# A change to a kernel

A Trainium2 kernel in raw Bass. Each change is traced through the code before it is run; then its result is given, and at the end why.

## The inputs

The reference program's inputs, by name, type and shape:

~~~text
x: float32 [32, 96, 48, 48]
L0_conv_in_proj_w: float32 [96, 96]
L0_conv_in_proj_b: float32 [96]
L0_conv_skip_w: float32 [1, 1, 5]
L0_conv_skip_b: float32 [1]
L0_conv_conv2d_w: float32 [96, 1, 3, 3]
L0_conv_conv2d_b: float32 [96]
L0_conv_local_w: float32 [96, 1, 3, 3]
L0_conv_local_b: float32 [96]
L0_conv_bn_gamma: float32 [96]
L0_conv_bn_beta: float32 [96]
L0_conv_x_proj_w: float32 [2, 38, 96]
L0_conv_dt_projs_w: float32 [2, 96, 6]
L0_conv_dt_projs_b: float32 [2, 96]
L0_conv_A_logs: float32 [192, 16]
L0_conv_Ds: float32 [192]
L0_conv_norm_gamma: float32 [96]
L0_conv_norm_beta: float32 [96]
L0_conv_out_proj_w: float32 [96, 96]
L0_conv_out_proj_b: float32 [96]
L0_ffn_W1: float32 [384, 96]
L0_ffn_b1: float32 [384]
L0_ffn_W2: float32 [96, 384]
L0_ffn_b2: float32 [96]
L1_conv_weight: float32 [96, 96, 3, 3]
L1_conv_bias: float32 [96]
L1_conv_offset_w: float32 [18, 96, 3, 3]
L1_conv_offset_b: float32 [18]
L1_conv_mask_w: float32 [9, 96, 3, 3]
L1_conv_mask_b: float32 [9]
L1_ffn_W1: float32 [384, 96]
L1_ffn_b1: float32 [384]
L1_ffn_W2: float32 [96, 384]
L1_ffn_b2: float32 [96]
~~~

## The kernel

This version passes the check below. Parts that the changes do not touch are left out, as marked.

~~~python
import numpy as np
import concourse.bass as bass
from concourse import mybir
from contextlib import ExitStack
F32 = mybir.dt.float32
BF16 = mybir.dt.bfloat16
F16 = mybir.dt.float16
FP8 = mybir.dt.float8e5
I32 = mybir.dt.int32
ALU = mybir.AluOpType
ACT = mybir.ActivationFunctionType
AX = mybir.AxisListType
IMAGES, C, H, W = 32, 96, 48, 48
L = H * W
PH, PW = H + 2, W + 2
CH = 8 * W
NCH = L // CH
P = 128
NT = L // P
K, N, DTR = 2, 16, 6
SC = 2 * CH
NSC = L // SC
HID = 4 * C
NHID = HID // P
TAPS = 9
# ... lines 26 to 59 left out
def build_program(nc, I, out, B=IMAGES):
    with ExitStack() as top:
        def sbt(ctx, name, shape, dt=F32):
            return ctx.enter_context(nc.sbuf_tensor(name, shape, dt))
        def sems(ctx, *names):
            got = {n: ctx.enter_context(nc.semaphore(n)) for n in names}
            return got
        ps = top.enter_context(nc.psum_tensor("ps", [P, 8, 512], F32))
        sorted_dram = nc.dram_tensor("sorted_rows", [L, C], F32, kind="Internal").ap()
        yrows_dram = nc.dram_tensor("scan_rows", [L, C], F32, kind="Internal").ap()
        local_dram = nc.dram_tensor("local_all", [B, C, L], F32, kind="Internal").ap()
        c_dram = nc.dram_tensor("c_rows", [2, N, SC], F32, kind="Internal").ap()
        mamba_dram = nc.dram_tensor("mamba_all", [B, C, L], F32, kind="Internal").ap()
        tables = [nc.dram_tensor(f"corners_{i}", [PH * PW, CORNERS * C], F32, kind="Internal").ap() for i in range(2)]
        sb = lambda name, shape, dt=F32: sbt(top, name, shape, dt)
        ident = sb("ident", [P, P])
        centring = sb("centring", [C, C])
        mean = sb("mean", [C, C])
        eps6 = sb("eps6", [P, 1])
# ... lines 79 to 88 left out
        zsum = sb("zsum", [C, B])
# ... lines 90 to 99 left out
        w_conv = first("w_conv", [C + 1, TAPS, C])
        w_local = first("w_local", [C, TAPS, C])
        a_neg = first("a_neg", [P, K, NG, CG])
        before = first("before", [P, P])
        ones = first("ones", [P, P])
        COL = {n: i for i, n in enumerate(
            ["conv_b", "local_b", "bn_g", "bn_b", "dt_b0", "dt_b1", "ds0", "ds1", "n_g", "n_b", "out_b", "skip_b",
             "def_b", "ds"])}
        col = {n: cols[:, i:i + 1] for n, i in COL.items()}
# ... lines 109 to 111 left out
        def clear(own, dma_sems):
            nc.all_engine_barrier()
            with nc.Block() as block:
                @block.sync
                def _(sp):
# ... lines 117 to 119 left out
                def _(pe):
# ... lines 121 to 123 left out
                def _(act):
# ... lines 125 to 127 left out
                def _(dve):
# ... lines 129 to 131 left out
                def _(pool):
# ... lines 133 to 136 left out
        with ExitStack() as ctx:
# ... lines 138 to 157 left out
            with nc.Block() as block:
                @block.sync
                def _(sp):
# ... lines 161 to 166 left out
                def _(pe):
# ... lines 168 to 176 left out
                def _(act):
# ... lines 178 to 195 left out
                def _(dve):
# ... lines 197 to 210 left out
                    dve.tensor_tensor(col["ds"], col["ds0"], col["ds1"], ALU.add)
# ... lines 212 to 217 left out
                        dve.tensor_copy(b1q[i][:], b1h[i][:])
                        dve.tensor_copy(b2q[i][:], b2h[i][:])
# ... lines 220 to 227 stand in the diff
                     "s_abs", "s_exp", "s_one", "s_err", "s_soft", "s_log", "s_relu", "s_sum", "s_dtx",
                     *[f"s_dtr{g}" for g in range(CG)], *[f"s_dxr{g}" for g in range(CG)],
                     *[f"s_crep{i}" for i in range(CRING)],
                     "s_breps", "s_decay", "s_carried", "s_drive", "s_scanned", "s_weighted",
                     "s_added", "s_y", "s_yturned", "s_yrows", "s_ystored",
                     "e_gather", "e_sq", "e_var", "e_root", "e_inv", "e_norm", "e_back", "e_out", "e_saved", "r_kept")
            dma = [S["o_scatter"], S["e_gather"]]
            own = [s for s in S.values() if s not in dma]
            weights = dict(ident=ident, centring=centring, mean=mean, ones=ones, before=before, w_conv=w_conv,
                           w_local=w_local, w_bc=w_bc, w_dt=w_dt, pick=pick, sel=sel, col=col, a_neg=a_neg, eps5=eps5,
                           eps6=eps6, zsum=zsum, stats=stats)
            dram = dict(x=I["x"], sorted=sorted_dram, yrows=yrows_dram, local=local_dram,
                        mamba=mamba_dram, c=c_dram)
            with ExitStack() as ctx:
                F = sems(top, "f_border")
                with nc.Block() as block:
                    @block.sync
                    def _(sp):
# ... lines 246 to 248 left out
                    def _(dve):
# ... lines 250 to 267 left out
        with ExitStack() as ctx:
# ... lines 269 to 275 left out
            with nc.Block() as block:
                @block.vector
                def _(dve):
# ... lines 279 to 297 left out
                def _(act):
# ... lines 299 to 305 left out
                def _(pe):
# ... lines 307 to 310 left out
        with ExitStack() as loop:
# ... lines 312 to 326 left out
            with ExitStack() as ctx:
                Z = sems(top, "z_set", "z_done")
                zero_rows = sbt(ctx, "zero_rows", [PH, CORNERS * C])
                with nc.Block() as block:
                    @block.vector
                    def _(dve):
# ... lines 333 to 338 left out
                    def _(sp):
# ... lines 340 to 356 left out
            dram = dict(x=I["x"], local=local_dram, mamba=mamba_dram, tables=tables, out=out)
# ... lines 358 to 368 left out
Q = K * NSC
NG, CG = 4, 3
GS = C // CG
ROUND = NG * CG
STEPS = Q * ROUND
# ... lines 374 to 410 stand in the diff
        xs=b("xs", [C, L]), y=b("y", [C, L]),
# ... lines 412 to 418 stand in the diff
    TPS = SC // P
# ... lines 420 to 429 stand in the diff
    third = lambda c: slice(c * SC, (c + 1) * SC)
    flat = ps[:].rearrange("p b c -> p (b c)")
    def wide(first, parts, n=SC):
        return flat[0:parts, first * 512:first * 512 + n]
# ... lines 434 to 441 left out
    def along(ap, k):
        return ap if k == 0 else ap[:, ::-1]
    def kept(s):
        return (s // ROUND) % NSC < NSC - 1
    def kept_until(s):
        return sum(kept(w) for w in range(s + 1))
# ... lines 448 to 459 stand in the diff
        for kind, at in (("back", back_at), ("eback", eback_at), ("seq", seq_at), ("dt", dt_at), ("bc", bc_at)):
            order_of_use += [(kind, at[s])] if s in at else []
        order_of_use += [("step", s)] if Sc else []
    use = {key: i for i, key in enumerate(order_of_use)}
    def bank_of(key):
        return 2 + 2 * (use[key] % 2)
# ... lines 466 to 471 left out
    def sub_chunk(u, start, length, count=NCH):
        v = u - start
        return (v // length, v % length) if 0 <= v < length * count else (None, None)
    with nc.Block() as block:
        @block.sync
        def _(sp):
# ... lines 478 to 510 left out
                sp.dma_start(dram["yrows"].rearrange("(t p) c -> p t c", p=P)[:, tiles],
                             srows[:, tiles]).then_inc(S["s_ystored"], 16)
# ... lines 513 to 515 left out
            for s in range(STEPS):
# ... lines 517 to 520 left out
                if s - 2 in bc_at:
                    store_c(bc_at[s - 2])
                if s in spread_at:
                    spread_steps(spread_at[s])
# ... lines 525 to 537 stand in the diff
                sp.wait_ge(S["e_saved"], 16 * NSC)
            if O:
                sp.wait_ge(S["o_stored"], 16 * NCH)
                sp.wait_ge(S["s_cstored"], 16 * len(rounds))
                for g in range(CG):
                    sp.wait_ge(S[f"s_dtr{g}"], 16 * NG * len(rounds))
                    sp.wait_ge(S[f"s_dxr{g}"], 16 * NG * len(rounds))
        @block.tensor
        def _(pe):
# ... lines 547 to 570 left out
            def sequence(i):
                wait_free(pe, ("seq", i))
# ... lines 573 to 586 stand in the diff
                q, ng, cg = cut(s)
                if s % ROUND == 0 and q >= 1:
                    pe.wait_ge(S["s_lo"], before(q) + 1)
                wait_free(pe, ("step", s))
# ... lines 591 to 594 left out
            def add_state(v):
                q, ng, cg = cut(v)
                pe.wait_ge(S["s_weighted"], v + 1)
                if v % ROUND == 0 and q:
                    pe.wait_ge(S["s_y"], q)
                for a, b in pieces:
                    m = pe.matmul(wide(BY, C)[:, a:b], Wt["sel"][:, cg, :], hc[:, v % HC, a:b],
# ... lines 602 to 647 stand in the diff
                    else:
                        pe.wait_ge(S["o_sim"], c)
                    for t in range(TPC):
# ... lines 651 to 657 stand in the diff
                    pe.wait_ge(S["o_cmp"], t + 1)
                    m = pe.matmul(ps[:, BS, t:t + 1], M["tie"][:, t % 2, :], M["one"][:], start=(t == 0),
                                  stop=(t == NT - 1), skip_group_check=True)
                    for b in range(t + 1, NT):
                        m = pe.matmul(ps[:, BS, b:b + 1], M["cmp"][:, t % 2, b * P:(b + 1) * P], M["one"][:],
                                      start=False, stop=False, skip_group_check=True)
                    m.then_inc(S["o_ranked"], 1)
# ... lines 665 to 676 stand in the diff
                    if part == LPARTS - 2:
                        m.then_inc(S["o_lconv"], 1)
            for s in range(STEPS):
# ... lines 680 to 687 left out
                if s in bc_at:
                    inputs_of(bc_at[s])
                if Sc:
                    replicate(s)
# ... lines 692 to 699 stand in the diff
            if Sc:
                for v in range(STEPS - LAG, STEPS):
                    add_state(v)
        @block.scalar
        def _(act):
            act.preload_act_table_set("natural_log_exp_and_others")
            steps = [0]
            def magnitude(q):
                i = before(q)
                bias = col[f"dt_b{direction(q)[0]}"]
# ... lines 710 to 740 left out
            def lower(q):
                act.wait_ge(S["s_r2"], before(q) + 1)
                act.activation(bq[64:96, q % 2, :], rest[64:96, :], ACT.Copy).then_inc(S["s_lo"], 1)
            def rows_of(i):
                c = backs[i][1]
                act.wait_ge(S["s_yturned"], i + 1)
                if O and not (E and i == 0):
                    act.wait_ge(S["o_dist"], 1)
                at = wide(bank_of(("back", i)), P, 1024)
                act.activation(srows[:, TPS * c:TPS * c + 5, :], at[:, 0:5 * C].rearrange("p (a b) -> p a b", b=C),
                               ACT.Copy)
                act.activation(srows[:, TPS * c + 5, :], at[:, 512:512 + C], ACT.Copy).then_inc(S["s_yrows"], 1)
# ... lines 753 to 758 left out
            def decays(s):
                q, ng, cg = cut(s)
                if ng == 0 and q >= 1:
                    act.wait_ge(S[f"s_dtr{cg}"], 16 * NG * (before(q) + 1))
                if s >= 3:
                    act.wait_ge(S["s_scanned"], s - 2)
                act.activation(decay[:, s % 3, :], dtr[:, q % 2, cg, :], ACT.Exp,
                               scale=Wt["a_neg"][:, direction(q)[0], ng, cg:cg + 1]).then_inc(S["s_decay"], 1)
            def keep(v):
# ... lines 768 to 823 stand in the diff
                if c is not None and part == LPARTS - 1:
                    act.wait_ge(S["o_lconv"], c + 1)
# ... lines 826 to 828 left out
                    act.activation(M["local"][:, c % 2, :], ps[0:C, BV, 0:CH], ACT.Identity,
                                   bias=col["local_b"]).then_inc(S["o_local"], 1)
                c, part = sub_chunk(s, LOCAL + LPARTS, LPARTS)
                if c is not None and part == 0:
                    act.wait_ge(S["o_local"], c + 1)
                    if c >= 1:
                        act.wait_ge(S["o_stored"], 16 * c)
                    act.dma_start(dram["local"][o_image][:, chunk(c)], M["local"][:, c % 2, :]).then_inc(S["o_stored"], 16)
            def end(s):
# ... lines 838 to 844 stand in the diff
                    step(act.activation(M["inv_y"][:], M["inv_y"][:], ACT.Exp, scale=-0.5))
                    act.activation(M["sq_y"][:], M["inv_y"][:], ACT.Square).then_inc(S["e_root"], 1)
# ... lines 847 to 865 stand in the diff
                    if s >= 1 and kept(s - 1):
                        keep(s - 1)
                if s in dt_at:
                    magnitude(dt_at[s])
                if s - 2 in dt_at:
                    logarithm(dt_at[s - 2])
                if s in bc_at:
# ... lines 873 to 880 stand in the diff
                    sequence(seq_at[s])
# ... lines 882 to 889 stand in the diff
        @block.vector
        def _(dve):
            def rounding(q):
                dve.wait_ge(S["s_one"], before(q) + 1)
                dve.scalar_tensor_tensor(out=mag[:], in0=one_e[:], scalar=-1.0, in1=mag[:],
                                         op0=ALU.add, op1=ALU.subtract).then_inc(S["s_err"], 1)
# ... lines 896 to 903 left out
            def drives(s):
                q, ng, cg = cut(s)
                if ng == 0 and q >= 1:
                    dve.wait_ge(S[f"s_dxr{cg}"], 16 * NG * (before(q) + 1))
                dve.wait_ge(S["s_breps"], s + 1)
                drive = wide(bank_of(("step", s)), P)
                dve.tensor_tensor(drive, dxr[:, q % 2, cg, :], drive, ALU.mult).then_inc(S["s_drive"], 1)
            def recurrence(v):
                q, ng, cg = cut(v)
# ... lines 913 to 927 stand in the diff
                dve.wait_ge(S["s_added"], ROUND * (q + 1))
                part = span(q)
                if q < NSC:
                    if E and q == 0:
                        dve.wait_ge(S["s_yturned"], 1)
                    dve.scalar_tensor_tensor(out=y[:, part], in0=xs[:, part], scalar=col["ds"],
                                             in1=wide(BY, C), op0=ALU.mult, op1=ALU.add).then_inc(S["s_y"], 1)
                else:
                    dve.wait_ge(S["s_y"], q)
                    dve.tensor_tensor(y[:, part], y[:, part], wide(BY, C), ALU.add).then_inc(S["s_y"], 1)
            steps = [0]
            def step(m):
                steps[0] += 1
# ... lines 941 to 998 stand in the diff
            def local_conv(s):
                c, part = sub_chunk(s, LOCAL + LPARTS, LPARTS)
                if c is not None and part == 1:
                    dve.wait_ge(S["o_local"], c + 1)
                    dve.bn_stats(Wt["stats"][:, bass.ds(o_image * NCH + c, 1), :].rearrange("p a b -> p (a b)"),
                                 M["local"][:, c % 2, :]).then_inc(S["o_stats"], 1)
            def end(s):
                n = s - E_NORM
                var_y, inv_y, sq_y, root_y = (M[name] for name in ("var_y", "inv_y", "sq_y", "root_y"))
                if n == 1:
                    dve.wait_ge(S["e_sq"], 1)
                    dve.tensor_reduce(var_y[:], unit[:, 0:NT, :], AX.X, ALU.add).then_inc(S["e_var"], 1)
# ... lines 1011 to 1016 left out
            for s in range(STEPS):
# ... lines 1018 to 1021 left out
                if s - 1 in dt_at:
                    rounding(dt_at[s - 1])
                if s in bc_at:
# ... lines 1025 to 1038 stand in the diff
                if Sc:
                    recurrence(s)
            if Sc:
                take_sum(Q - 1)
        @block.gpsimd
        def _(pool):
# ... lines 1045 to 1048 left out
            def step_sizes(q):
                pool.wait_ge(S["s_relu"], before(q) + 1)
                pool.wait_ge(S["s_soft"], before(q) + 1)
                pool.tensor_tensor(rel[:], rel[:], mag[:], ALU.add).then_inc(S["s_sum"], 1)
            def step_inputs(q):
                pool.wait_ge(S["s_sum"], before(q) + 1)
                pool.tensor_tensor(mag[:], rel[:], xs[:, span(q)], ALU.mult).then_inc(S["s_dtx"], 1)
# ... lines 1056 to 1068 stand in the diff
                        pool.wait_ge(S["o_rows"], NCH)
# ... lines 1070 to 1082 stand in the diff
                if Sc:
                    g = s // CG
                    if s % CG == 0:
                        pool.wait_ge(S[f"s_crep{g % CRING}"], 16 * NG * (g // CRING + 1))
# ... lines 1087 to 1096 stand in the diff
                    step_sizes(dt_at[s - 4])
                if s - 5 in dt_at:
                    step_inputs(dt_at[s - 5])
# ... lines 1100 to 1107 stand in the diff
                pool.wait_ge(S["o_scatter"], 16 * NT)
SUBS = 4
# ... lines 1110 to 1131 left out
def pass_two(nc, ps, S, M, Wt, dram, parity, d_image, c_image, load):
# ... lines 1133 to 1137 left out
    BM, BN, BV, BH, BT, BW = 0, 1, 2, 3, 5, 7
    col, ident = Wt["col"], Wt["ident"]
    part = lambda c: slice(c * CH, (c + 1) * CH)
# ... lines 1141 to 1165 left out
    def positions(dve, first, last):
        def step(m):
            done[0] += 1
            m.then_inc(S["p_index"], 1)
            dve.wait_ge(S["p_index"], done[0])
# ... lines 1171 to 1183 left out
        step(dve.scalar_tensor_tensor(out=up[:, 0], in0=fl[:, 0], scalar=float(PW), in1=fl[:, 1],
                                      op0=ALU.mult, op1=ALU.add))
# ... lines 1186 to 1193 left out
    with nc.Block() as block:
        @block.sync
        def _(sp):
# ... lines 1197 to 1221 left out
        def _(pool):
# ... lines 1223 to 1243 left out
        def _(pe):
# ... lines 1245 to 1563 left out
    ds = g[z + "Ds"].reshape(K, C)
# ... lines 1565 to 1582 left out
def kernel(**inputs):
# ... lines 1584 to 1587 left out
    I = {k: nc.dram_tensor(f"in_{k}", v.shape, mybir.dt.from_np(v.dtype), kind="ExternalInput").ap()
# ... lines 1589 to 1593 left out
~~~

## The check

Each version is built for the chip and then run in the instruction-level simulator with its race detector on. The run must end, and the outputs must be finite and agree with the reference within bounds. A version can fail by a data race, a semaphore race, a deadlock, NaN or inf, wrong values, a read of memory that it has not written, or a refusal by the build. The simulator fills memory that was never written with NaN and refuses most reads of bytes that still belong to an earlier tile.

## Change 1, to the kernel above

~~~diff
--- before.py
+++ after.py
@@ -220,8 +220,8 @@
             nc.all_engine_barrier()
         with ExitStack() as loop:
             M = pass_one_memory(sbt, loop)
-            S = sems(loop, "n_x", "n_ctr", "n_sq", "n_var", "n_inv", "n_xn", "a_step", "v_step", "o_conv", "o_silu",
-                     "o_padded", "o_turned", "o_rows", "o_centre", "o_rowsq", "o_len", "o_root", "o_diff",
+            S = sems(loop, "n_x", "n_ctr", "n_sq", "n_var", "n_inv", "n_xn", "n_conv", "n_silu", "a_step", "v_step",
+                     "o_turned", "o_rows", "o_centre", "o_rowsq", "o_len", "o_root", "o_diff",
                      "o_diffsq", "o_dist", "o_rep", "o_sim", "o_cmp", "o_ranked", "o_lconv", "o_local", "o_stats",
                      "o_stored", "o_rank", "o_scatter",
                      "s_rows", "s_turned", "s_xs", "s_bc", "s_dt", "s_hi", "s_cq", "s_cstored", "s_r1", "s_mid", "s_r2", "s_lo",
@@ -374,37 +374,35 @@
 HC = 4
 CRING = 3
 LAG = 3
-E_TURN = 2
+HR = 4
+E_TURN = 1
 E_GATHER = 5
 GATHERS = 2
-E_NORM = E_GATHER + NT // GATHERS + 1
-E_BACK = E_NORM + 7
-O_TURN = 2 * NCH + 1
-O_DIST = O_TURN + NCH
-O_REP = O_DIST + 8
-O_CMP = O_REP + NCH + 1
+E_NORM = 16
+E_BACK = (22, 23, 24)
+O_DIST = NCH
+O_REP = O_DIST + 9
+O_CMP = 26
 O_RANK = O_CMP + NT + 1
-SCATTERS = 3
-O_END = O_RANK + 1 + NT // SCATTERS
-LOCAL = 20
-LTAPS = 3
-LPARTS = TAPS // LTAPS + 1
-LOAD_X = 22
-LOAD_ROWS = 53
-SEQ = (55, 59, 63)
-NORM = 48
+SCATTERS = 2
+LOCAL = 0
+LTAPS = 2
+LPARTS = (TAPS + LTAPS - 1) // LTAPS + 1
+LOAD_X = 9
+LOAD_ROWS = 57
+SEQ = (60, 64, 66)
+NORM = 46
+CONV = NORM + 6
 CEN_TILE = NT
-def places_of(s):
-    until = lambda s: min(s, O_CMP) + max(0, 3 * (s - O_CMP) // 2)
-    return range(until(s), min(until(s + 1), O_END) if s < STEPS - 1 else O_END)
+DT_AT = (2, 14, 25, 34, 44, 61)
+BC_AT = (3, 16, 27, 38, 51, 63)
 def pass_one_memory(sbt, ctx):
     b = lambda name, shape, dt=F32: sbt(ctx, name, shape, dt)
     return dict(
         x=b("x_in", [C, L]), xn=b("xnp", [P, PH, PW]), xpad=b("xcp", [C, PH, PW]), sim=b("sim", [P, L]),
         rows=b("rows", [P, NT + 1, C]), unit=b("unit", [P, NT + 1, C]), cmp=b("cmp", [P, 2, L], BF16),
-        tie=b("tie", [P, 2, P], BF16), one=b("one", [P, 1], BF16), squares=b("squares", [C, CH]),
-        inv=b("inv", [C, CH]), newton=b("newton", [C, CH]), local=b("local_c", [C, 2, CH]), eout=b("eout", [C, SC]),
-        rlen=b("rlen", [P, NT + 1]), flag=b("flag", [P, NT + 1]), dist=b("dist", [P, NT]),
+        tie=b("tie", [P, 2, P], BF16), one=b("one", [P, 1], BF16), work=b("work", [C, 3, CH]), local=b("local_c", [C, 2, CH]), eout=b("eout", [C, SC]),
+        zpart=b("zpart", [C, NCH]), rlen=b("rlen", [P, NT + 1]), flag=b("flag", [P, NT + 1]), dist=b("dist", [P, NT]),
         not_after=b("not_after", [P, NT]), var_y=b("var_y", [P, NT]),
         inv_y=b("inv_y", [P, NT]), sq_y=b("sq_y", [P, NT]), root_y=b("root_y", [P, NT]),
         rank_o=b("rank_o", [P, NT], I32), rank_s=b("rank_s", [P, NT], I32), rank_e=b("rank_e", [P, NT], I32),
@@ -412,7 +410,7 @@
         mag=b("mag", [C, SC]), one_e=b("one_e", [C, SC]), rel=b("rel", [C, SC]), rest=b("rest", [C, SC]),
         bq=b("bq", [C, 2, SC], BF16), cq=b("cq", [2 * N, SC]),
         dtr=b("dtr", [P, 2, CG, SC]), dxr=b("dxr", [P, 2, CG, SC]), crep=b("crep", [P, CRING, SC]),
-        decay=b("decay", [P, 3, SC]), h=b("h", [P, 3, SC]), hc=b("hc", [P, HC, SC]), carry=b("carry", [P, 2, ROUND]))
+        decay=b("decay", [P, 3, SC]), h=b("h", [P, HR, SC]), hc=b("hc", [P, HC, SC]), carry=b("carry", [P, 2, ROUND]))
 def pass_one(nc, ps, S, M, Wt, dram, e_image, s_image, o_image, n_image):
     E, Sc, O, Nx = e_image is not None, s_image is not None, o_image is not None, n_image is not None
     TPC = CH // P
@@ -420,10 +418,12 @@
     BY, BS, BV = 0, 6, 7
     col, ident = Wt["col"], Wt["ident"]
     x, xn, xpad, sim, rows, unit = (M[n] for n in ("x", "xn", "xpad", "sim", "rows", "unit"))
-    inv, newton, squares = M["inv"], M["newton"], M["squares"]
+    inv, newton, squares = (M["work"][:, i, :] for i in range(3))
+    eout = (M["eout"][:], M["work"][:, 0:2, :].rearrange("p a b -> p (a b)"))
     xs, y, bq, cq, carry = (M[n] for n in ("xs", "y", "bq", "cq", "carry"))
     srows = unit[:, 0:NT, :]
-    tiles_of = sim[:, 0:NT * C].rearrange("p (t c) -> p t c", c=C)
+    ordered = sim[:, 0:NT * C].rearrange("p (t c) -> p t c", c=C)
+    ended = M["cmp"][:].rearrange("p a l -> p (a l)").bitcast(F32)[:, 0:NT * C].rearrange("p (t c) -> p t c", c=C)
     mag, one_e, rel, rest = M["mag"], M["one_e"], M["rel"], M["rest"]
     dtr, dxr, crep, decay, h, hc = (M[n] for n in ("dtr", "dxr", "crep", "decay", "h", "hc"))
     chunk = lambda c: slice(c * CH, (c + 1) * CH)
@@ -448,12 +448,12 @@
     rounds = [q for q in range(1, Q) if Sc] + [Q] * O
     def before(q):
         return rounds.index(q)
-    dt_at = {max(1, ROUND * (q - 2) + 9): q for q in rounds}
-    bc_at = {ROUND * (q - 1) + (3 if q < Q else 1): q for q in rounds}
-    spread_at = {max(6, ROUND * (q - 1) + 2): q for q in rounds}
+    dt_at = {DT_AT[q - 1]: q for q in rounds}
+    bc_at = {BC_AT[q - 1]: q for q in rounds}
+    spread_at = {max(DT_AT[q - 1] + 5, ROUND * (q - 1) + 1): q for q in rounds}
     backs = [(E_TURN, 0)] * E + [(ROUND * (q + 1) + 8, direction(q)[1]) for q in range(NSC, Q - 1) if Sc]
     back_at = {s: i for i, (s, _) in enumerate(backs)}
-    eback_at = {E_BACK + 2 * i: i for i in range(NSC) if E}
+    eback_at = {s: i for i, s in enumerate(E_BACK) if E}
     seq_at = {s: i for i, s in enumerate(SEQ) if O}
     order_of_use = []
     for s in range(STEPS):
@@ -525,13 +525,12 @@
                 if Nx and s == LOAD_X:
                     if O:
                         sp.wait_ge(S["o_turned"], NCH)
-                        sp.wait_ge(S["o_padded"], NCH)
                         sp.wait_ge(S["o_centre"], 1)
                     sp.dma_start(x[:], dram["x"][n_image]).then_inc(S["n_x"], 16)
                 if O and s == LOAD_ROWS:
                     sp.wait_ge(S["o_scatter"], 16 * NT)
                     sp.wait_ge(S["o_cmp"], NT)
-                    sp.dma_start(tiles_of, dram["sorted"].rearrange("(t p) c -> p t c", p=P)).then_inc(S["s_rows"], 16)
+                    sp.dma_start(ordered, dram["sorted"].rearrange("(t p) c -> p t c", p=P)).then_inc(S["s_rows"], 16)
             if backs:
                 sp.wait_ge(S["s_ystored"], 16 * len(backs))
             if E:
@@ -573,14 +572,14 @@
                 if i == 0:
                     pe.wait_ge(S["s_rows"], 16)
                 for t in range(TPS):
-                    m = pe.transpose(wide(bank_of(("seq", i)), C)[:, t * P:(t + 1) * P], tiles_of[:, TPS * i + t, :],
+                    m = pe.transpose(wide(bank_of(("seq", i)), C)[:, t * P:(t + 1) * P], ordered[:, TPS * i + t, :],
                                      ident[:])
                 m.then_inc(S["s_turned"], 1)
             def end_back(i):
                 pe.wait_ge(S["e_norm"], i + 1)
                 wait_free(pe, ("eback", i))
                 for t in range(TPS):
-                    m = pe.transpose(wide(bank_of(("eback", i)), C)[:, t * P:(t + 1) * P], tiles_of[:, TPS * i + t, :],
+                    m = pe.transpose(wide(bank_of(("eback", i)), C)[:, t * P:(t + 1) * P], ended[:, TPS * i + t, :],
                                      ident[:])
                 m.then_inc(S["e_back"], 1)
             def replicate(s):
@@ -602,46 +601,48 @@
                                   start=(v % ROUND == 0), stop=(v % ROUND == ROUND - 1))
                 m.then_inc(S["s_added"], 1)
             def normalise(s):
-                c, part = sub_chunk(s, NORM, 2)
+                c, part = sub_chunk(s, NORM, 3)
                 if c is not None and part == 0:
                     if c == 0:
                         pe.wait_ge(S["n_x"], 16)
+                        if E:
+                            pe.wait_ge(S["e_saved"], 16 * NSC)
                         if O:
                             pe.wait_ge(S["o_rank"], 1)
-                            pe.wait_ge(S["o_local"], NCH)
                     else:
                         pe.wait_ge(S["n_xn"], c)
                     pe.matmul(ps[0:C, BS, 0:CH], Wt["centring"][:], x[:, chunk(c)],
                               start=True, stop=True).then_inc(S["n_ctr"], 1)
                 if c is not None and part == 1:
                     pe.wait_ge(S["n_sq"], c + 1)
-                    pe.matmul(ps[0:C, BV, 0:CH], Wt["mean"][:], squares[:], start=True, stop=True).then_inc(S["n_var"], 1)
-            def order(u):
-                c, part = sub_chunk(u, 0, 2)
+                    pe.matmul(ps[0:C, BS, 0:CH], Wt["mean"][:], squares, start=True, stop=True).then_inc(S["n_var"], 1)
+                c, part = sub_chunk(s, CONV, 3)
                 if c is not None:
-                    if part == 0 and c >= 2:
-                        pe.wait_ge(S["o_silu"], c - 1)
-                    for t in range(5 * part, min(5 * part + 5, TAPS)):
-                        m = pe.matmul(ps[0:C, BS + c % 2, 0:CH], Wt["w_conv"][:, t, :],
+                    if part == 0:
+                        pe.wait_ge(S["n_xn"], min(c + 2, NCH))
+                        if c >= 1:
+                            pe.wait_ge(S["n_silu"], c)
+                        elif O:
+                            pe.wait_ge(S["o_local"], NCH)
+                    for t in range(3 * part, 3 * part + 3):
+                        m = pe.matmul(ps[0:C, BV, 0:CH], Wt["w_conv"][:, t, :],
                                       xn[0:C + 1, 8 * c + t // 3:8 * c + t // 3 + 8, t % 3:t % 3 + W],
                                       start=(t == 0), stop=(t == TAPS - 1))
-                    if part == 1:
-                        m.then_inc(S["o_conv"], 1)
-                g, _ = sub_chunk(u, O_TURN, 1)
-                if g is not None:
-                    if g == 0:
-                        pe.wait_ge(S["o_silu"], NCH)
-                    if g >= 2:
-                        pe.wait_ge(S["o_rows"], g - 1)
+                    if part == 2:
+                        m.then_inc(S["n_conv"], 1)
+            def order(s):
+                if s < NCH:
+                    if s >= 1:
+                        pe.wait_ge(S["o_rows"], s)
                     for t in range(TPC):
-                        m = pe.transpose(ps[:, BS + g % 2, t * C:(t + 1) * C],
-                                         x[:, chunk(g)][:, t * P:(t + 1) * P], ident[0:C, 0:C])
+                        m = pe.transpose(ps[:, BS, t * C:(t + 1) * C],
+                                         x[:, chunk(s)][:, t * P:(t + 1) * P], ident[0:C, 0:C])
                     m.then_inc(S["o_turned"], 1)
-                if u == O_DIST:
+                if s == O_DIST:
                     pe.wait_ge(S["o_rows"], NCH)
                     pe.matmul(ps[:, BS, 0:C], x[:, CENTRE:CENTRE + 1].to_broadcast([C, P]), ident[0:C, 0:C], start=True,
                               stop=True).then_inc(S["o_centre"], 1)
-                c, _ = sub_chunk(u, O_REP, 1)
+                c, _ = sub_chunk(s, O_REP, 1)
                 if c is not None:
                     if c == 0:
                         pe.wait_ge(S["o_dist"], 1)
@@ -651,7 +652,7 @@
                         m = pe.transpose(ps[:, BS, t * P:(t + 1) * P],
                                          M["dist"][:, TPC * c + t:TPC * c + t + 1].to_broadcast([P, P]), ident[:])
                     m.then_inc(S["o_rep"], 1)
-                t, _ = sub_chunk(u, O_CMP + 1, 1, NT)
+                t, _ = sub_chunk(s, O_CMP + 1, 1, NT)
                 if t is not None:
                     if t == 0:
                         pe.wait_ge(S["o_sim"], NCH)
@@ -665,12 +666,9 @@
             def local_conv(s):
                 c, part = sub_chunk(s, LOCAL, LPARTS)
                 if c is not None and part < LPARTS - 1:
-                    if s == LOCAL:
-                        pe.wait_ge(S["o_padded"], NCH)
-                        pe.wait_ge(S["o_rows"], NCH)
                     if part == 0 and c >= 1:
                         pe.wait_ge(S["o_local"], c)
-                    for t in range(LTAPS * part, LTAPS * part + LTAPS):
+                    for t in range(LTAPS * part, min(LTAPS * part + LTAPS, TAPS)):
                         m = pe.matmul(ps[0:C, BV, 0:CH], Wt["w_local"][:, t, :],
                                       xpad[:, 8 * c + t // 3:8 * c + t // 3 + 8, t % 3:t % 3 + W],
                                       start=(t == 0), stop=(t == TAPS - 1))
@@ -692,8 +690,7 @@
                     if s >= LAG:
                         add_state(s - LAG)
                 if O:
-                    for u in places_of(s):
-                        order(u)
+                    order(s)
                     local_conv(s)
                 if Nx:
                     normalise(s)
@@ -768,56 +765,54 @@
                 q = v // ROUND
                 last = SC - 1 if q < NSC else 0
                 act.wait_ge(S["s_scanned"], v + 1)
-                act.activation(carry[:, q % 2, v % ROUND:v % ROUND + 1], h[:, v % 3, last:last + 1],
+                act.activation(carry[:, q % 2, v % ROUND:v % ROUND + 1], h[:, v % HR, last:last + 1],
                                ACT.Copy).then_inc(S["s_carried"], 1)
             def step(m):
                 steps[0] += 1
                 m.then_inc(S["a_step"], 1)
                 act.wait_ge(S["a_step"], steps[0])
             def normalise(s):
-                c, part = sub_chunk(s, NORM, 2)
+                c, part = sub_chunk(s, NORM, 3)
                 if c is not None and part == 0:
                     act.wait_ge(S["n_ctr"], c + 1)
                     if c >= 1:
                         act.wait_ge(S["n_var"], c)
-                    act.activation(squares[:], ps[0:C, BS, 0:CH], ACT.Square).then_inc(S["n_sq"], 1)
+                    act.activation(squares, ps[0:C, BS, 0:CH], ACT.Square)
+                    act.activation(xn[0:C, 1 + 8 * c:9 + 8 * c, 1:1 + W],
+                                   ps[0:C, BS, 0:CH].rearrange("p (r x) -> p r x", x=W), ACT.Copy).then_inc(S["n_sq"], 1)
                 if c is not None and part == 1:
                     act.wait_ge(S["n_var"], c + 1)
                     if c >= 1:
                         act.wait_ge(S["n_xn"], c)
-                    step(act.activation(inv[:], ps[0:C, BV, 0:CH], ACT.Ln, bias=Wt["eps6"][0:C]))
-                    step(act.activation(inv[:], inv[:], ACT.Exp, scale=-0.5))
-                    act.activation(newton[:], inv[:], ACT.Square).then_inc(S["n_inv"], 1)
-            def order(u):
-                c, part = sub_chunk(u, 2, 2)
-                if c is not None and part == 0:
-                    act.wait_ge(S["o_conv"], c + 1)
-                    act.activation(x[:, chunk(c)], ps[0:C, BS + c % 2, 0:CH], ACT.Silu,
-                                   bias=col["conv_b"]).then_inc(S["o_silu"], 1)
-                g, _ = sub_chunk(u, O_TURN + 1, 1)
-                if g is not None:
-                    act.wait_ge(S["o_turned"], g + 1)
-                    act.activation(rows[:, TPC * g:TPC * (g + 1), :],
-                                   ps[:, BS + g % 2, 0:TPC * C].rearrange("p (a b) -> p a b", b=C),
+                    step(act.activation(inv, ps[0:C, BS, 0:CH], ACT.Ln, bias=Wt["eps6"][0:C]))
+                    step(act.activation(inv, inv, ACT.Exp, scale=-0.5))
+                    act.activation(newton, inv, ACT.Square).then_inc(S["n_inv"], 1)
+                c, part = sub_chunk(s, CONV, 3)
+                if c is not None and part == 2:
+                    act.wait_ge(S["n_conv"], c + 1)
+                    act.activation(x[:, chunk(c)], ps[0:C, BV, 0:CH], ACT.Silu, bias=col["conv_b"]).then_inc(S["n_silu"], 1)
+            def order(s):
+                if s < NCH:
+                    act.wait_ge(S["o_turned"], s + 1)
+                    act.activation(rows[:, TPC * s:TPC * (s + 1), :],
+                                   ps[:, BS, 0:TPC * C].rearrange("p (a b) -> p a b", b=C),
                                    ACT.Copy).then_inc(S["o_rows"], 1)
-                if u == O_DIST + 1:
+                if s == O_DIST + 1:
                     act.wait_ge(S["o_centre"], 1)
                     act.activation(rows[:, CEN_TILE, :], ps[:, BS, 0:C], ACT.Copy).then_inc(S["o_rows"], 1)
                     act.wait_ge(S["o_rows"], NCH + 1)
                     if E:
-                        act.wait_ge(S["e_var"], 1)
+                        act.wait_ge(S["s_ystored"], 16)
                     act.activation(unit[:], rows[:], ACT.Square).then_inc(S["o_rowsq"], 1)
-                if u == O_DIST + 3:
+                if s == O_DIST + 3:
                     act.wait_ge(S["o_len"], 1)
                     act.activation(M["rlen"][:], M["rlen"][:], ACT.Sqrt).then_inc(S["o_root"], 1)
-                if u == O_DIST + 5:
+                if s == O_DIST + 6:
                     act.wait_ge(S["o_diff"], 1)
                     act.activation(unit[:, 0:NT, :], unit[:, 0:NT, :], ACT.Square).then_inc(S["o_diffsq"], 1)
-                c, _ = sub_chunk(u, O_REP, 1)
+                c, _ = sub_chunk(s, O_REP, 1)
                 if c is not None:
                     act.wait_ge(S["o_rep"], c + 1)
-                    if E and c == 0:
-                        act.wait_ge(S["e_back"], NSC)
                     act.activation(sim[:, chunk(c)], ps[:, BS, 0:CH], ACT.Copy).then_inc(S["o_sim"], 1)
             def local_conv(s):
                 c, part = sub_chunk(s, LOCAL, LPARTS)
@@ -838,7 +833,9 @@
                 n = s - E_NORM
                 if n == 0:
                     act.wait_ge(S["e_gather"], 16 * NT)
-                    act.activation(unit[:, 0:NT, :], tiles_of, ACT.Square).then_inc(S["e_sq"], 1)
+                    if O:
+                        act.wait_ge(S["o_dist"], 1)
+                    act.activation(unit[:, 0:NT, :], ended, ACT.Square).then_inc(S["e_sq"], 1)
                 if n == 2:
                     act.wait_ge(S["e_var"], 1)
                     step(act.activation(M["inv_y"][:], M["var_y"][:], ACT.Ln, bias=Wt["eps5"][:], scale=1.0 / C))
@@ -847,19 +844,19 @@
                 if 4 <= n < 4 + NSC:
                     act.wait_ge(S["e_inv"], 1)
                     for t in range(TPS * (n - 4), TPS * (n - 3)):
-                        m = act.activation(tiles_of[:, t, :], tiles_of[:, t, :], ACT.Copy, scale=M["root_y"][:, t:t + 1])
+                        m = act.activation(ended[:, t, :], ended[:, t, :], ACT.Copy, scale=M["root_y"][:, t:t + 1])
                     m.then_inc(S["e_norm"], 1)
+                if s - 1 in eback_at:
+                    i = eback_at[s - 1]
+                    act.wait_ge(S["e_out"], i + 1)
+                    act.dma_start(dram["mamba"][e_image][:, third(i)], eout[i % 2]).then_inc(S["e_saved"], 16)
                 if s in eback_at:
                     i = eback_at[s]
                     act.wait_ge(S["e_back"], i + 1)
-                    if i >= 1:
-                        act.wait_ge(S["e_saved"], 16 * i)
-                    act.activation(M["eout"][:], wide(bank_of(("eback", i)), C), ACT.Identity,
+                    if i >= 2:
+                        act.wait_ge(S["e_saved"], 16 * (i - 1))
+                    act.activation(eout[i % 2], wide(bank_of(("eback", i)), C), ACT.Identity,
                                    bias=col["n_b"], scale=col["n_g"]).then_inc(S["e_out"], 1)
-                if s - 1 in eback_at:
-                    i = eback_at[s - 1]
-                    act.wait_ge(S["e_out"], i + 1)
-                    act.dma_start(dram["mamba"][e_image][:, third(i)], M["eout"][:]).then_inc(S["e_saved"], 16)
             for s in range(STEPS):
                 if Sc:
                     decays(s)
@@ -873,8 +870,8 @@
                     inputs(bc_at[s])
                 if s - 1 in bc_at:
                     middle(bc_at[s - 1])
-                if s - 3 in bc_at:
-                    lower(bc_at[s - 3])
+                if s - 5 in bc_at:
+                    lower(bc_at[s - 5])
                 if s in back_at:
                     rows_of(back_at[s])
                 if s in seq_at:
@@ -882,8 +879,7 @@
                 if E:
                     end(s)
                 if O:
-                    for u in places_of(s):
-                        order(u)
+                    order(s)
                     local_conv(s)
                 if Nx:
                     normalise(s)
@@ -913,15 +909,15 @@
                 k = direction(q)[0]
                 dve.wait_ge(S["s_decay"], v + 1)
                 dve.wait_ge(S["s_drive"], v + 1)
-                if v >= 3:
-                    dve.wait_ge(S["s_weighted"], v - 2)
-                    if kept_until(v - 3):
-                        dve.wait_ge(S["s_carried"], kept_until(v - 3))
+                if v >= HR:
+                    dve.wait_ge(S["s_weighted"], v - HR + 1)
+                    if kept_until(v - HR):
+                        dve.wait_ge(S["s_carried"], kept_until(v - HR))
                 first = 0.0
                 if q % NSC:
                     dve.wait_ge(S["s_carried"], kept_until(v - ROUND))
                     first = carry[:, (q - 1) % 2, v % ROUND:v % ROUND + 1]
-                dve.tensor_tensor_scan(along(h[:, v % 3, :], k), along(decay[:, v % 3, :], k),
+                dve.tensor_tensor_scan(along(h[:, v % HR, :], k), along(decay[:, v % 3, :], k),
                                        along(wide(bank_of(("step", v)), P), k), first,
                                        ALU.mult, ALU.add).then_inc(S["s_scanned"], 1)
             def take_sum(q):
@@ -941,58 +937,60 @@
                 m.then_inc(S["v_step"], 1)
                 dve.wait_ge(S["v_step"], steps[0])
             def normalise(s):
-                c, part = sub_chunk(s, NORM, 2)
-                if c is not None and part == 1:
+                c, part = sub_chunk(s, NORM, 3)
+                if c is not None and part == 2:
                     dve.wait_ge(S["n_inv"], c + 1)
-                    step(dve.scalar_tensor_tensor(out=newton[:], in0=ps[0:C, BV, 0:CH], scalar=1e-6, in1=newton[:],
+                    step(dve.scalar_tensor_tensor(out=newton, in0=ps[0:C, BS, 0:CH], scalar=1e-6, in1=newton,
                                                   op0=ALU.add, op1=ALU.mult))
-                    step(dve.scalar_tensor_tensor(out=newton[:], in0=newton[:], scalar=-3.0, in1=inv[:],
+                    step(dve.scalar_tensor_tensor(out=newton, in0=newton, scalar=-3.0, in1=inv,
                                                   op0=ALU.add, op1=ALU.mult))
-                    if O and c == 0:
-                        dve.wait_ge(S["o_conv"], NCH)
-                    rows_of = lambda ap: ap.rearrange("p (r x) -> p r x", x=W)
-                    dve.scalar_tensor_tensor(out=xn[0:C, 1 + 8 * c:9 + 8 * c, 1:1 + W], in0=rows_of(ps[0:C, BS, 0:CH]),
-                                             scalar=-0.5, in1=rows_of(newton[:]), op0=ALU.mult,
-                                             op1=ALU.mult).then_inc(S["n_xn"], 1)
-                if s == NORM + 2 * NCH + 1:
+                    centred = xn[0:C, 1 + 8 * c:9 + 8 * c, 1:1 + W]
+                    dve.scalar_tensor_tensor(out=centred, in0=centred, scalar=-0.5,
+                                             in1=newton.rearrange("p (r x) -> p r x", x=W), op0=ALU.mult,
+                                             op1=ALU.mult, accum_out=M["zpart"][:, c:c + 1]).then_inc(S["n_xn"], 1)
+                if s == NORM + 3 * NCH + 1:
                     dve.wait_ge(S["n_xn"], NCH)
-                    dve.tensor_reduce(Wt["zsum"][:, bass.ds(n_image, 1)], xn[0:C], AX.XY, ALU.add)
-            def order(u):
+                    dve.tensor_reduce(Wt["zsum"][:, bass.ds(n_image, 1)], M["zpart"][:], AX.X, ALU.add)
+            def order(s):
                 rlen, flag, dist = M["rlen"], M["flag"], M["dist"]
                 across = lambda ap: ap.unsqueeze(2).to_broadcast([P, ap.shape[1], C])
-                if u == O_DIST + 2:
+                if s == O_DIST + 2:
                     dve.wait_ge(S["o_rowsq"], 1)
                     dve.tensor_reduce(rlen[:], unit[:], AX.X, ALU.add).then_inc(S["o_len"], 1)
-                if u == O_DIST + 4:
+                if s == O_DIST + 4:
                     dve.wait_ge(S["o_root"], 1)
                     step(dve.tensor_scalar(rlen[:], rlen[:], 1e-12, None, ALU.max))
                     dve.tensor_scalar(flag[:], rlen[:], 1e-12, None, ALU.is_le)
                     step(dve.reciprocal(rlen[:], rlen[:]))
                     step(dve.tensor_tensor(unit[:], rows[:], across(rlen[:]), ALU.mult))
+                if s == O_DIST + 5:
                     dve.tensor_tensor(unit[:, 0:NT, :], unit[:, 0:NT, :],
                                       unit[:, CEN_TILE:CEN_TILE + 1, :].to_broadcast([P, NT, C]),
                                       ALU.subtract).then_inc(S["o_diff"], 1)
-                if u == O_DIST + 6:
+                if s == O_DIST + 7:
                     dve.wait_ge(S["o_diffsq"], 1)
                     step(dve.tensor_reduce(dist[:], unit[:, 0:NT, :], AX.X, ALU.add))
+                if s == O_DIST + 8:
                     step(dve.tensor_tensor(dist[:], dist[:], flag[:, 0:NT], ALU.add))
                     step(dve.tensor_scalar(flag[:, CEN_TILE:], flag[:, CEN_TILE:], -1.0, 1.0, ALU.mult, ALU.add))
                     dve.tensor_scalar(dist[:], dist[:], flag[:, CEN_TILE:], None, ALU.mult).then_inc(S["o_dist"], 1)
-                t, _ = sub_chunk(u, O_CMP, 1, NT)
+                t, _ = sub_chunk(s, O_CMP, 1, NT)
                 if t is not None:
                     cmp, tie = M["cmp"][:, t % 2, :], M["tie"][:, t % 2, :]
-                    s = dist[:, t:t + 1]
+                    value = dist[:, t:t + 1]
                     e = (t + 1) * P
                     if t == 0:
                         dve.wait_ge(S["o_dist"], 1)
                         dve.wait_ge(S["o_sim"], NCH)
+                        if E:
+                            dve.wait_ge(S["e_back"], NSC)
                     if t >= 2:
                         dve.wait_ge(S["o_ranked"], t - 1)
-                    dve.tensor_scalar(cmp[:, t * P:L], sim[:, t * P:L], s, float(t * P - L), ALU.is_ge, ALU.add,
+                    dve.tensor_scalar(cmp[:, t * P:L], sim[:, t * P:L], value, float(t * P - L), ALU.is_ge, ALU.add,
                                       accum_out=M["not_after"][:, t:t + 1])
-                    dve.scalar_tensor_tensor(out=tie, in0=sim[:, e - P:e], scalar=s, in1=Wt["before"][:],
+                    dve.scalar_tensor_tensor(out=tie, in0=sim[:, e - P:e], scalar=value, in1=Wt["before"][:],
                                              op0=ALU.is_equal, op1=ALU.mult).then_inc(S["o_cmp"], 1)
-                if u == O_RANK:
+                if s == O_RANK:
                     dve.wait_ge(S["o_ranked"], NT)
                     step(dve.tensor_tensor(M["rank_o"][:], ps[:, BS, 0:NT], M["not_after"][:], ALU.subtract))
                     dve.tensor_copy(M["rank_s"][:], M["rank_o"][:]).then_inc(S["o_rank"], 1)
@@ -1025,14 +1023,13 @@
                     remainder(bc_at[s])
                 if E:
                     end(s)
-                if Sc and s == E_BACK:
+                if Sc and s == E_NORM:
                     if E:
                         dve.wait_ge(S["e_gather"], 16 * NT)
                     dve.tensor_copy(M["rank_e"][:], M["rank_s"][:]).then_inc(S["r_kept"], 1)
                     dve.wait_ge(S["r_kept"], 1)
                 if O:
-                    for u in places_of(s):
-                        order(u)
+                    order(s)
                     local_conv(s)
                 if Nx:
                     normalise(s)
@@ -1056,13 +1053,8 @@
             def remainder_low(q):
                 pool.wait_ge(S["s_mid"], before(q) + 1)
                 pool.tensor_tensor(rest[:], rest[:], bq[:, q % 2, :], ALU.subtract).then_inc(S["s_r2"], 1)
-            def order(u):
-                c, part = sub_chunk(u, 3, 2)
-                if c is not None and part == 0:
-                    pool.wait_ge(S["o_silu"], c + 1)
-                    pool.tensor_copy(xpad[:, 1 + 8 * c:9 + 8 * c, 1:1 + W],
-                                     x[:, chunk(c)].rearrange("p (r x) -> p r x", x=W)).then_inc(S["o_padded"], 1)
-                g, _ = sub_chunk(u, O_RANK + 1, 1, NT // SCATTERS)
+            def order(s):
+                g, _ = sub_chunk(s, O_RANK + 1, 1, NT // SCATTERS)
                 if g is not None:
                     if g == 0:
                         pool.wait_ge(S["o_rank"], 1)
@@ -1070,13 +1062,21 @@
                     for t in range(SCATTERS * g, SCATTERS * (g + 1)):
                         pool.indirect_dma_start(dram["sorted"], bass.IndirectOffsetOnAxis(M["rank_o"][:, t:t + 1], 0),
                                                 rows[:, t, :], None).then_inc(S["o_scatter"], 16)
+            def pad(s):
+                c, part = sub_chunk(s, CONV + 3, 3)
+                if c is not None and part == 0:
+                    pool.wait_ge(S["n_silu"], c + 1)
+                    if O and c == 0:
+                        pool.wait_ge(S["o_lconv"], NCH)
+                    pool.tensor_copy(xpad[:, 1 + 8 * c:9 + 8 * c, 1:1 + W],
+                                     x[:, chunk(c)].rearrange("p (r x) -> p r x", x=W))
             def gather(s):
                 g, _ = sub_chunk(s, E_GATHER, 1, NT // GATHERS)
                 if g is not None:
                     if g == 0:
                         pool.wait_ge(S["s_ystored"], 16)
                     for t in range(GATHERS * g, GATHERS * (g + 1)):
-                        pool.indirect_dma_start(tiles_of[:, t, :], None, dram["yrows"],
+                        pool.indirect_dma_start(ended[:, t, :], None, dram["yrows"],
                                                 bass.IndirectOffsetOnAxis(M["rank_e"][:, t:t + 1], 0)
                                                 ).then_inc(S["e_gather"], 16)
             for s in range(STEPS):
@@ -1087,10 +1087,10 @@
                     pool.wait_ge(S["s_scanned"], s + 1)
                     if s >= HC:
                         pool.wait_ge(S["s_added"], s - HC + 1)
-                    pool.tensor_tensor(hc[:, s % HC, :], h[:, s % 3, :], crep[:, g % CRING, :],
+                    pool.tensor_tensor(hc[:, s % HC, :], h[:, s % HR, :], crep[:, g % CRING, :],
                                        ALU.mult).then_inc(S["s_weighted"], 1)
-                if s - 2 in bc_at:
-                    remainder_low(bc_at[s - 2])
+                if s - 3 in bc_at:
+                    remainder_low(bc_at[s - 3])
                 if s - 3 in dt_at:
                     softplus(dt_at[s - 3])
                 if s - 4 in dt_at:
@@ -1100,8 +1100,9 @@
                 if E:
                     gather(s)
                 if O:
-                    for u in places_of(s):
-                        order(u)
+                    order(s)
+                if Nx:
+                    pad(s)
             if E:
                 pool.wait_ge(S["e_gather"], 16 * NT)
             if O:
~~~

### Trace

1. The hunks in order.
 - Semaphores: `o_conv`, `o_silu`, `o_padded` go; `n_conv`, `n_silu` come.
 - Constants: `HR = 4`, new step numbers, `work` [C,3,CH] for `squares`/`inv`/`newton`, new `zpart`.
 - `h` has `HR` slots; `eout` becomes a pair, its second half in `work[:, 0:2]`; `ended` is a view of `cmp`, `ordered` of `sim`.
 - `dt_at`, `bc_at`, `spread_at` and `eback_at` come from lists.
 - SP: the `o_padded` wait before the x load goes.
 - PE: `normalise` has three parts in BS, and the convolution moves into it in BV; `order` loses `places_of`; `local_conv` loses two waits.
 - ACT: copies the centred chunk into `xn`, does the silu under Nx, and in `end` moves the save ahead of the next activation.
 - DVE: `HR` waits, `accum_out` into `zpart`, `order` re-spaced.
 - Pool: `pad` under Nx, gather into `ended`, remainder and lower later.

2. Sizes: L=2304, CH=384, NCH=6, SC=768, NSC=3, Q=6, ROUND=12, STEPS=72, NT=18. `LPARTS`=(9+1)//2+1=6, so local chunks take steps 0..35 and the last store falls at 36. O_DIST=6, O_REP=15, O_CMP=26, O_RANK=45, scatters 46..54, LOAD_ROWS=57. CONV=52, with its last part at 69 and the last pad at 70. All lie below 72.

3. Do the `h` slots stay safe? At v=4 the scan writes slot 0 after `s_weighted >= 1`, which is product 0. At v=71 it waits for 68, product 67, the last user of slot 3. The carried wait uses `kept_until(v - HR)`, the same slot. Pool and `keep` index with `% HR`. Closed.

4. Is `xn` ordered? ACT copies chunk c after `n_ctr`, with `n_sq` on the copy, the second of two ACT instructions. PE waits `n_sq`, raises `n_var`; ACT waits it and raises `n_inv`; DVE waits `n_inv` and reads and writes `centred`. BS is rewritten by the mean matmul only after `n_sq`, and by the next centring after `n_xn >= c`. Convolution c reads rows 8c..8c+9, which belong to chunks c-1, c and c+1; its wait is `min(c + 2, NCH)`: 2 at c=0, 5 at c=3, 6 at c=5. The norm copy at that step goes to chunk c+2, from row 8c+17. Closed.

5. Is x overwritten too early? Silu c writes chunk c after `n_conv`, which follows `n_xn >= c + 1`, hence the centring of that chunk. The load at step 9 waits `o_turned` 6 and `o_centre`, which cover the transposes and the centre read. Pad reads after `n_silu`, and waits `o_lconv` 6 before touching `xpad`. Closed by those waits.

6. Are the banks exclusive? BV holds the local convolution until `o_local` 6, which the first convolution awaits; afterwards `n_silu >= c` guards it. BS holds the transposes (each waits `o_rows >= s`), centre, repeats and ranks; `o_rank` precedes centring. Closed.

7. Does `ended` collide with `cmp`? Gathers run at steps 5..13; `ended` is last read by the transposes behind `e_back`. DVE waits `e_back >= 3` at O_CMP, before `cmp` is written. 18*96=1728 fp32 fit in 2*2304 bf16 (2304 fp32). `unit` is squared at E_NORM=16 only after `o_dist`, raised at step 14. Closed.

8. Does the quantised pipeline meet its users? `lower` now falls at BC_AT+5: 8, 21, 32, 43, 56, 68. Rounds 1..5 need it at 12, 24, 36, 48, 60. Pool supplies `s_r2` at +3. No cycle appears there.

9. `zpart`: each column is written by `accum_out` for c=0..5, and the reduce at step 65 waits `n_xn >= 6`. The last part 2 is at 46+15+2=63. Written before read.

10. The `eout` pair. Which bytes does `eout[1]` share? `inv` and `newton`, written from step 47; PE waits `e_saved >= 48` before the first centring, so all three saves precede them. That use closes.

11. Reuse of `eout[0]`, ACT, by hand with `E_BACK = (22, 23, 24)`.
 - Step 22: wait `e_back >= 1`, activation into `eout[0]`, `e_out` 1.
 - Step 23: wait `e_out >= 1`, `dma_start` save 0 from `eout[0]`, +16 on `e_saved`; then, for i=1, no `e_saved` wait, activation into `eout[1]`.
 - Step 24: wait `e_out >= 2`, `dma_start` save 1 from `eout[1]`, +16 on the same `e_saved`; then i=2: wait `e_back >= 3`, `e_saved >= 16 * (2 - 1)` = 16, activation into `eout[0]`.
 Is save 0 known to be finished when the wait passes?

12. Nothing between the two `dma_start` lines waits for `e_saved`. `e_out >= 2` comes from ACT's own activation and says nothing of save 0. So two DMAs are in flight on one semaphore when the wait for 16 stands. The Trainium skill's DMA page, on two DMAs in flight that share one semaphore, says engine completions of the later one can fill the count of the earlier. It adds that two DMAs on one queue are not ordered by the queue. Save 1 can thus give part of the 16 while save 0 is still reading `eout[0]`.

13. Did the old order have this? There save i-1 was issued at the step after its activation, with `E_BACK + 2 * i` spacing, and activation i waited `16 * i`, the total of every save issued so far. Only the full count could meet it. The change lets the wait be one save short of what is issued. `o_stored` keeps the total form: `16 * c` before save c. The new wait stands alone among the visible ones on `e_saved`.

14. Another partial count: `s_ystored >= 16`, awaited by ACT at step 7 and by Pool at 5. The second store follows `rows_of(1)` at step 56, which ACT runs after its own wait, and the scan chain puts it behind Pool's. Closed.

15. Ranking: the `e_saved >= 16` wait can be met by increments of save 0 and save 1 in any pass with E, whatever the step timing. The data consequence, activation 2 overwriting `eout[0]` under save 0, is the same fault seen on memory. No deadlock, operand or unwritten read was found elsewhere. Expected: the race detector reports the wait on `e_saved` as a semaphore race.

Verdict before the run: it fails with a semaphore race (chance of passing: 14 in 100).

### Result

The version failed with a semaphore race.

~~~text
SemaphoreRace: Activation (I-6242) waits for semaphore $186 e_saved >= 16, which can be met by Activation (I-6222) (incremented it to 16) and also by Activation (I-6239) (incremented it to 32): on hardware the wait may pass after either.
~~~

## Trying a fix

Steps 11 and 12 found it: I-6242 is activation 2's wait for 16, while save 0 (I-6222, to 16) and save 1 (I-6239, to 32) are both in flight. ACT must wait for save 0 before issuing save 1; that wait then protects `eout[0]` too.

~~~diff
--- before.py
+++ after.py
@@ -850,10 +850,10 @@
                     i = eback_at[s - 1]
                     act.wait_ge(S["e_out"], i + 1)
+                    if i >= 1:
+                        act.wait_ge(S["e_saved"], 16 * i)
                     act.dma_start(dram["mamba"][e_image][:, third(i)], eout[i % 2]).then_inc(S["e_saved"], 16)
                 if s in eback_at:
                     i = eback_at[s]
                     act.wait_ge(S["e_back"], i + 1)
-                    if i >= 2:
-                        act.wait_ge(S["e_saved"], 16 * (i - 1))
                     act.activation(eout[i % 2], wide(bank_of(("eback", i)), C), ACT.Identity,
                                    bias=col["n_b"], scale=col["n_g"]).then_inc(S["e_out"], 1)
~~~

Save 1 now follows a wait for 16 and save 2 a wait for 32, each the total issued so far. At step 24 the wait for 16 comes before activation 2, so `eout[0]` is free. The final count stays 48, and no wait precedes its own increments, so no cycle arises. The remaining risk is another fault of this large change, behind the first message or in left-out lines. Chance of passing: 80 in 100.

The patched version passed the check.

The run confirms that the reported race is gone and no other fault shows; the patched version was not run on a chip. The patch cures the fault but adds more order than needed. "ACT must wait for save 0 before issuing save 1" is too strong: counting each buffer's saves apart would also do. Saves can no longer overlap each other, though a save still overlaps the next activation. Save 2's new wait for 32 protects no buffer, and no run tested it alone.

## Why change 1 failed

The rule is in the Trainium skill's DMA page: when two DMAs in flight share one semaphore, the later one's engine completions can fill the count meant for the earlier. Before the change, activation i waited for `16 * i` with only saves 0 to i-1 issued, so nothing later could help to meet it.

On a chip, by that page, activation 2 may overwrite `eout[0]` while save 0 still reads it (not run).

The trace in hindsight. The trace's forecast of a semaphore race was right. Steps 11 and 12 decided it, and step 13's contrast with the old wait holds. Step 1 lists `lower` under Pool, though ACT runs it.

Step 8's "No cycle appears there" leans partly on omitted lines, and step 14's "the scan chain" was named without quoting its waits. The patched version keeps both places unchanged and passed, which settles those doubts for the check only.

To carry over. When a wait before a DMA buffer is reused counts fewer transfers than have been issued on its semaphore, check each transfer that it does not count. Its increment is safe if it is ordered after the wait, or after the increments that the wait counts. If it is ordered after neither, give each buffer its own semaphore, or wait for the counted transfers before that one is issued.
